# A change to a kernel

A Trainium2 kernel in Tile for eight cores. Each change is traced through the code before it is run; then its result is given, and at the end why.

## The inputs

From the reference program:

~~~python
kernel_name = 'mk_macaron_d1_jaxref_r8_677331'
~~~

The reference program's inputs, by name, type and shape, before any split over the cores:

~~~text
L0_attn_x: bfloat16 [4, 512, 256]
L0_attn_w_qkv: bfloat16 [768, 256]
L0_attn_b_qkv: bfloat16 [768]
L0_attn_w_out: bfloat16 [256, 256]
L0_attn_b_out: bfloat16 [256]
L0_ffn_Wr: bfloat16 [256, 12]
L0_ffn_br: bfloat16 [12]
L0_ffn_w1: bfloat16 [12, 256, 640]
L0_ffn_b1: bfloat16 [12, 640]
L0_ffn_w2: bfloat16 [12, 640, 256]
L0_ffn_b2: bfloat16 [12, 256]
L0_ffn_Wp1: bfloat16 [256, 128]
L0_ffn_bp1: bfloat16 [128]
L0_ffn_Wp2: bfloat16 [128, 1]
L0_ffn_bp2: bfloat16 [1]
~~~

## The kernel

This version passes the check below.

~~~python
import math
from contextlib import ExitStack
import ml_dtypes
import numpy as np
import concourse.bass as bass
import concourse.tile as tile
from concourse import mybir
from concourse.replica_groups import CoreAddress, get_dma_mask_from_physical, logical_to_physical_core_id
F32 = mybir.dt.float32
BF = mybir.dt.bfloat16
F16 = mybir.dt.float16
I32 = mybir.dt.int32
ACT = mybir.ActivationFunctionType
ALU = mybir.AluOpType
AX = mybir.AxisListType
ENG = mybir.EngineType
E, I, D, H = 12, 640, 256, 16
NI = I // 128
NB = 6
GROUPS = [list(range(8))]
def input_shard_spec():
    return {"L0_attn_x": (("core_a", "core_b"), "hbm", None)}
def _tables():
    bf = ml_dtypes.bfloat16
    start = 2.0 ** (-2.0 ** (-(math.log2(H) - 3)))
    slopes = np.array([start ** (i + 1) for i in range(H)], dtype=np.float32)
    lam = np.exp(-slopes.astype(np.float64))
    pos = np.arange(128)
    diff = pos[None, :] - pos[:, None]
    causal = np.where(diff >= 0, lam[:, None, None] ** np.maximum(diff, 0), 0.0)
    mask = np.zeros((128, 4, 4, 128))
    qdec = np.zeros((128, 2, 256))
    ldec = np.zeros((128, 2))
    for h in range(H):
        m, j, r = h // 8, (h % 8) // 2, h % 2
        mask[:, j, 2 * m + r, :] = causal[h]
        p0 = 16 * (h % 8)
        qdec[p0 : p0 + 16, m, :] = lam[h] ** (np.arange(256) + 1.0)[None, :]
        ldec[p0 : p0 + 16, m] = lam[h] ** 128
    kdec = lam[None, :] ** (127.0 - pos[:, None])
    diag = np.kron(np.eye(8), np.ones((16, 1)))
    par = np.stack([(pos // 16) % 2 == 0, (pos // 16) % 2 == 1], 1)
    slot = pos[:, None] + 128.0 * np.arange(NB)[None, :]
    return {
        "f32": np.concatenate([np.eye(128), slot, kdec, ldec, diag, par], 1).astype(np.float32),
        "b16": np.concatenate([np.eye(128), diff > 0, np.tile(np.arange(256.0) + 1, (128, 1)), pos[:, None] + 1, pos[:, None] + 129], 1).astype(bf),
        "row": np.tile(np.arange(768.0), (128, 1)).astype(np.float16),
        "mask": mask.reshape(128, 2048).astype(bf),
        "qdec": qdec.reshape(128, 512).astype(bf),
        "half": np.stack([np.full((128, 1), float(r % 2)) for r in range(8)]).astype(np.float32),
    }
def kernel(tc, ins, outs):
    nc = tc.nc
    out = outs[0]
    es = ExitStack()
    const = es.enter_context(tc.sbuf_pool(name="const", bufs=1))
    work = es.enter_context(tc.sbuf_pool(name="work", bufs=2))
    hpool = es.enter_context(tc.sbuf_pool(name="hp", bufs=3))
    psum = es.enter_context(tc.psum_pool(name="psum", bufs=1))
    banks = [psum.tile([128, 512], F32, name=f"bank{i}") for i in range(8)]
    turn = [0]
    def ps():
        turn[0] = (turn[0] + 1) % 8
        return banks[turn[0]]
    tabs = {k: nc.inline_tensor(v, name="tab_" + k) for k, v in _tables().items()}
    nc.scalar.preload_act_table_set("natural_log_exp_and_others")
    es.enter_context(tc.manual_schedule(engines={ENG.PE, ENG.Activation, ENG.DVE, ENG.SP}))
    xin = const.tile([128, 2, D], BF, name="xin")
    nc.sync.dma_start(out=xin[:], in_=ins["L0_attn_x"][0].rearrange("(t p) d -> p t d", p=128))
    tf = const.tile([128, 162], F32, name="tf")
    nc.sync.dma_start(out=tf[:], in_=tabs["f32"][:, :])
    ident, slot, kdec, ldec, diag, par = tf[:, 0:128], tf[:, 128:134], tf[:, 134:150], tf[:, 150:152], tf[:, 152:160], tf[:, 160:162]
    tb = const.tile([128, 514], BF, name="tb")
    nc.scalar.dma_start(out=tb[:], in_=tabs["b16"][:, :])
    identb, tri, iota, tok = tb[:, 0:128], tb[:, 128:256], tb[:, 256:512], tb[:, 512:514]
    wr = const.tile([128, 2, E], BF, name="wr")
    nc.scalar.dma_start(out=wr[:], in_=ins["L0_ffn_Wr"][:, :].rearrange("(k p) e -> p k e", p=128))
    brt = const.tile([128, E], BF, name="brt")
    nc.gpsimd.dma_start(out=brt[:], in_=ins["L0_ffn_br"][:].partition_broadcast(128))
    bpad = const.tile([128, I + D], BF, name="bpad")
    nc.vector.memset(bpad[:], 0.0)
    nc.scalar.dma_start(out=bpad[0:E, 0:I], in_=ins["L0_ffn_b1"][:, :])
    nc.scalar.dma_start(out=bpad[0:E, I:], in_=ins["L0_ffn_b2"][:, :])
    rows = const.tile([128, 768], F16, name="rows")
    brow = const.tile([128, 1024], BF, name="brow")
    esel = const.tile([128, E, 256], BF, name="esel")
    for e in range(E):
        nc.gpsimd.tensor_copy(esel[:, e, :], ident[:, e : e + 1].to_broadcast([128, 256]))
    nc.gpsimd.memset(brow[:], 0.0)
    w1, w2 = [], []
    for e in range(E):
        a = const.tile([128, 2, I], BF, name=f"w1_{e}")
        b = const.tile([128, NI, D], BF, name=f"w2_{e}")
        nc.sync.dma_start(out=a[:], in_=ins["L0_ffn_w1"][e].rearrange("(k p) i -> p k i", p=128))
        nc.sync.dma_start(out=b[:], in_=ins["L0_ffn_w2"][e].rearrange("(k p) d -> p k d", p=128))
        if e == 0:
            nc.sync.dma_start(out=rows[:], in_=tabs["row"][:, :])
        w1.append(a)
        w2.append(b)
    wp1 = const.tile([128, 2, 128], BF, name="wp1")
    nc.sync.dma_start(out=wp1[:], in_=ins["L0_ffn_Wp1"][:, :].rearrange("(k p) f -> p k f", p=128))
    pb = const.tile([128, 3], BF, name="pb")
    nc.sync.dma_start(out=pb[:, 0:1], in_=ins["L0_ffn_bp1"][:].rearrange("(p o) -> p o", o=1))
    nc.sync.dma_start(out=pb[:, 1:2], in_=ins["L0_ffn_Wp2"][:, :])
    nc.sync.dma_start(out=pb[:, 2:3], in_=ins["L0_ffn_bp2"][:].partition_broadcast(128))
    wqkv = const.tile([128, 6, D], BF, name="wqkv")
    nc.sync.dma_start(out=wqkv[:], in_=ins["L0_attn_w_qkv"][:, :].rearrange("(k p) d -> p k d", p=128))
    wo = const.tile([128, 2, D], BF, name="wo")
    nc.sync.dma_start(out=wo[:], in_=ins["L0_attn_w_out"][:, :].rearrange("(k p) d -> p k d", p=128))
    nc.sync.dma_start(out=brow[0:1, 0:768], in_=ins["L0_attn_b_qkv"][:].rearrange("(o f) -> o f", o=1))
    nc.sync.dma_start(out=brow[0:1, 768:1024], in_=ins["L0_attn_b_out"][:].rearrange("(o f) -> o f", o=1))
    qdec = const.tile([128, 2, 256], BF, name="qdec")
    nc.sync.dma_start(out=qdec[:], in_=tabs["qdec"][:, :].rearrange("p (a b) -> p a b", a=2))
    mask = const.tile([128, 4, 512], BF, name="mask")
    nc.sync.dma_start(out=mask[:], in_=tabs["mask"][:, :].rearrange("p (a b) -> p a b", a=4))
    pid = nc.gpsimd.partition_id()
    half = const.tile([128, 1], F32, name="half")
    nc.gpsimd.dma_start(out=half[:], in_=tabs["half"][bass.ds(pid, 1), :, :].rearrange("o p f -> p (o f)"))
    pidv = nc.vector.partition_id()
    base = (pidv // 2) * 2
    basep = (nc.tensor.partition_id() // 2) * 2
    full = const.tile([128, 8, 2 * D], BF, name="full")
    nc.gpsimd.memset(full[:], 0.0)
    onesb = const.tile([128, 128], BF, name="onesb")
    nc.vector.memset(onesb[:], 1.0)
    epsb = const.tile([128, 1], F32, name="epsb")
    nc.vector.memset(epsb[:], 1e-5)
    for b in (6, 7):
        nc.vector.memset(banks[b][:], 0.0)
    def xchg(dst, src):
        with tc.collective(replica_groups=GROUPS, shared_outs=[dst[:]], sems=1) as cc:
            inc = cc.remote_dma_broadcast_einops(dst[:], src, remote_sem=cc.sems[0], repeat="R p f -> S p R f")
            cc.wait_inc(cc.sems[0], inc, acquire=[dst[:]])
    def stats(xt, produce=None, second=None):
        st = work.tile([128, 2, 6], F32, name="lnst")
        mv = work.tile([128, 2, 2], F32, name="lnmv")
        for t in range(2):
            if produce:
                produce(t)
            nc.vector.bn_stats(st[:, t, :], xt[:, t, :])
        for t in range(2):
            nc.vector.bn_aggr(mv[:, t, :], st[:, t, :])
        rstd = work.tile([128, 2], F32, name="rstd")
        nc.scalar.activation(rstd[:], mv[:, :, 1], ACT.Ln, bias=epsb[:])
        nc.scalar.activation(rstd[:], rstd[:], ACT.Exp, scale=-0.5)
        if second:
            second()
        nm = work.tile([128, 2], F32, name="nm")
        nc.vector.scalar_tensor_tensor(nm[:], mv[:, :, 0], -1.0, rstd[:], ALU.mult, ALU.mult)
        return mv, rstd, nm
    def normalize(xt, mv, rstd, nm, split, name="xn"):
        xn = work.tile([128, 2, D], BF, name=name)
        for t in range(2):
            if split and t == 0:
                nc.vector.tensor_scalar(xn[:, t, :], xt[:, t, :], mv[:, t, 0:1], rstd[:, t : t + 1], ALU.subtract, ALU.mult)
            else:
                nc.scalar.activation(xn[:, t, :], xt[:, t, :], ACT.Identity, bias=nm[:, t : t + 1], scale=rstd[:, t : t + 1])
        return xn
    pw = ps()
    for k in range(2):
        nc.tensor.matmul(pw[:, 0:E], onesb[:], wr[:, k, :], start=k == 0, stop=k == 1)
    wsum = const.tile([128, E], F32, name="wsum")
    nc.vector.tensor_copy(wsum[:], pw[:, 0:E])
    def warm(n, bank):
        for _ in range(n):
            nc.tensor.matmul(banks[bank][:], onesb[:], esel[:, 0:2, :].rearrange("p a c -> p (a c)"), start=True, stop=True)
    def ffn(xt, exact, name, during, after, st):
        parts = [work.tile([128, 2, D], BF, name="xhi")]
        if not exact:
            parts.append(work.tile([128, 2, D], BF, name="xlo"))
        hs = []
        for t in range(2):
            bank = ps()
            pt = bank[:].bitcast(BF) if exact else bank[:]
            for k in range(2):
                nc.tensor.transpose(pt[:, k * 128 : k * 128 + 128], xt[:, t, k * 128 : k * 128 + 128], identb if exact else ident)
            src = pt[:, 0:256].rearrange("p (k c) -> p k c", k=2)
            nc.scalar.copy(parts[0][:, :, t * 128 : t * 128 + 128], src)
            hs.append(src)
        mv, rstd, nm = st()
        if exact:
            br = const.tile([128, E], F32, name="br")
            nc.vector.tensor_copy(br[:], brt[:])
            gp["br"] = br
        xn = normalize(xt, mv, rstd, nm, False)
        if not exact:
            for t in range(2):
                c = slice(t * 128, t * 128 + 128)
                nc.vector.tensor_tensor(parts[1][:, :, c], hs[t], parts[0][:, :, c], ALU.subtract)
        shift = work.tile([128, 2, E], F32, name="shift")
        for t in range(2):
            nc.vector.scalar_tensor_tensor(shift[:, t, :], wsum[:], nm[:, t : t + 1], gp["br"][:], ALU.mult, ALU.add)
        pl = ps()
        for t in range(2):
            n = 0
            for part in parts:
                for k in range(2):
                    nc.tensor.matmul(pl[:, t * E : t * E + E], part[:, k, t * 128 : t * 128 + 128], wr[:, k, :],
                                     start=n == 0, stop=n == 2 * len(parts) - 1)
                    n += 1
        warm(2, 7)
        lg = work.tile([128, 2, E], F32, name="lg")
        mx = work.tile([128, 2, 8], F32, name="mx")
        mk = work.tile([128, 2, E], BF, name="mk")
        for t in range(2):
            nc.vector.scalar_tensor_tensor(lg[:, t, :], pl[:, t * E : t * E + E], rstd[:, t : t + 1], shift[:, t, :], ALU.mult, ALU.add)
        for t in range(2):
            nc.vector.max(mx[:, t, :], lg[:, t, :])
        nc.vector.tensor_tensor(mk[:], lg[:], mx[:, :, 2:3].to_broadcast([128, 2, E]), ALU.is_ge)
        pr = banks[6]
        nc.tensor.matmul(pr[:, 24:36], onesb[:], mk[:, 0, :], start=True, stop=False)
        nc.tensor.matmul(pr[:, 24:36], onesb[:], mk[:, 1, :], start=False, stop=True)
        nc.tensor.matmul(pr[:, 0:12], tri, mk[:, 0, :], start=True, stop=True)
        nc.tensor.matmul(pr[:, 12:24], tri, mk[:, 1, :], start=True, stop=False)
        nc.tensor.matmul(pr[:, 12:24], onesb[:], mk[:, 0, :], start=False, stop=True)
        warm(1, 7)
        iv = work.tile([128, 2 * E], I32, name="iv")
        nc.vector.tensor_scalar(iv[0:1, 0:E], pr[0:1, 24:36], 1.0, None, ALU.max)
        pos1 = work.tile([128, 2, E], F32, name="pos1")
        rank = pr[:, 0:24].rearrange("p (t e) -> p t e", t=2)
        nc.vector.scalar_tensor_tensor(pos1[:], rank, 1.0, mk[:], ALU.add, ALU.mult)
        def w(ap, eng, e, two=False):
            return ap.shape_from_register(eng.shape_register(e + (E if two else 0)))
        Yt = const.tile([128, 2, 1024], BF, name="Yt")
        S, X, h = {}, {}, {}
        def onehot(e):
            S[e] = hpool.tile([128, 2, 256], BF, name="S")
            for t in range(2):
                o, i = (S[e][:, t, :], iota) if e < 2 else (w(S[e][:, t, :], nc.vector, e), w(iota, nc.vector, e))
                nc.vector.tensor_scalar(o, i, pos1[:, t, e : e + 1], None, ALU.is_equal)
        def gather(e):
            g = banks[5]
            for k in range(2):
                for t in range(2):
                    nc.tensor.matmul(w(g[:, k * 256 : k * 256 + 256], nc.tensor, e), xn[:, t, k * 128 : k * 128 + 128],
                                     w(S[e][:, t, :], nc.tensor, e), start=t == 0, stop=t == 1)
            X[e] = hpool.tile([128, 2, 256], BF, name="X")
            nc.vector.tensor_copy(w(X[e][:], nc.vector, e, True), w(g[:].rearrange("p (k c) -> p k c", k=2), nc.vector, e, True))
        def up(e):
            h[e] = hpool.tile([128, NI, 256], BF, name="h")
            for i in range(NI):
                bank = banks[4] if i == 4 else banks[e % 2 + 2 * (i // 2)]
                c = (e % 2 if i == 4 else i % 2) * 256
                o = w(bank[:, c : c + 256], nc.tensor, e)
                for k in range(2):
                    nc.tensor.matmul(o, w1[e][:, k, i * 128 : i * 128 + 128], w(X[e][:, k, :], nc.tensor, e), start=k == 0, stop=False)
                nc.tensor.matmul(o, bpad[:, i * 128 : i * 128 + 128], w(esel[:, e, :], nc.tensor, e), start=False, stop=True)
                if i == 1:
                    nc.scalar.activation(w(h[e][:, 0:2, :], nc.scalar, e, True),
                                         w(bank[:].rearrange("p (k c) -> p k c", k=2), nc.scalar, e, True), ACT.Relu)
                elif i == 3:
                    nc.vector.tensor_scalar(w(h[e][:, 2:4, :], nc.vector, e, True),
                                            w(bank[:].rearrange("p (k c) -> p k c", k=2), nc.vector, e, True), 0.0, None, ALU.max)
                elif i == 4:
                    nc.scalar.activation(w(h[e][:, 4, :], nc.scalar, e), w(bank[:, c : c + 256], nc.scalar, e), ACT.Relu)
        def down(e):
            y = banks[6 + e % 2]
            for k in range(2):
                if e == E - 1:
                    y = banks[7 - k]
                o = w(y[:, k * 256 : k * 256 + 256], nc.tensor, e)
                for i in range(NI):
                    nc.tensor.matmul(o, w2[e][:, i, k * 128 : k * 128 + 128], w(h[e][:, i, :], nc.tensor, e), start=i == 0, stop=False)
                nc.tensor.matmul(o, bpad[:, I + k * 128 : I + k * 128 + 128], w(esel[:, e, :], nc.tensor, e), start=False, stop=True)
            if e == E - 1:
                flip(2)
                flip(3)
                for k in range(2):
                    nc.scalar.copy(Yt[:, k, bass.ds(offr[e], 256)], banks[7 - k][:, k * 256 : k * 256 + 256])
                return
            nc.scalar.copy(Yt[:, :, bass.ds(offr[e], 256)], y[:].rearrange("p (k c) -> p k c", k=2))
        why = "counts of a 0/1 mask over the 256 tokens of the core, clamped to 1..256"
        why2 = "exclusive prefix sums of counts that add up to 768"
        def shapes(eng, et, both):
            _, cnt = nc.values_load_multi_w_load_instructions(iv[0:1, 0:E], engines=[et], min_val=1, max_val=256,
                                                              skip_runtime_bounds_check_because=why)
            one, two, row = eng.to_reg(1), eng.to_reg(2), eng.to_reg(256)
            for g0 in range(0, E, 4):
                eng.move_shape([eng.shape_register(e) for e in range(g0, g0 + 4)],
                               [[(one, cnt[e]), (one, one), (one, one), (one, one)] for e in range(g0, g0 + 4)])
                if both:
                    eng.move_shape([eng.shape_register(E + e) for e in range(g0, g0 + 4)],
                                   [[(one, cnt[e]), (row, two), (one, one), (one, one)] for e in range(g0, g0 + 4)])
        onehot(0)
        onehot(1)
        shapes(nc.tensor, ENG.PE, False)
        shapes(nc.vector, ENG.DVE, True)
        shapes(nc.scalar, ENG.Activation, True)
        gather(0)
        off = work.tile([128, 16 + E], F32, name="off")
        tmp = work.tile([128, 16 + E], F32, name="offb")
        nc.vector.memset(off[:, 0:17], 0.0)
        nc.vector.memset(tmp[:, 0:16], 0.0)
        nc.vector.tensor_copy(off[:, 17 : 16 + E], pr[:, 24:35])
        src, dst = off, tmp
        for sh in (1, 2, 4, 8):
            nc.vector.tensor_tensor(dst[:, 16:], src[:, 16:], src[:, 16 - sh : 16 + E - sh], ALU.add)
            src, dst = dst, src
        offs = src[:, 16:]
        nc.vector.tensor_copy(iv[0:1, E:], offs[0:1, :])
        _, offr = nc.values_load_multi_w_load_instructions(iv[0:1, E:], engines=[ENG.Activation], min_val=0, max_val=768,
                                                           skip_runtime_bounds_check_because=why2)
        up(0)
        mine = work.tile([128, 2 * E], F32, name="mine")
        nc.vector.tensor_copy(mine[:, E:], pr[:, 24:36])
        ex = work.tile([128, 2, E], F32, name="ex")
        nc.vector.tensor_tensor(ex[:], lg[:], mx[:, :, 0:1].to_broadcast([128, 2, E]), ALU.subtract)
        nc.scalar.activation(ex[:], ex[:], ACT.Exp)
        gather(1)
        onehot(2)
        z = work.tile([128, 2, 1], F32, name="z")
        nc.vector.reduce_sum(z[:], ex[:], axis=AX.X)
        nc.vector.reciprocal(z[:], z[:])
        q = work.tile([128, 2, E], F32, name="q")
        nc.vector.scalar_tensor_tensor(q[:], ex[:], 1.0, z[:].to_broadcast([128, 2, E]), ALU.subtract, ALU.mult)
        nc.scalar.activation(q[:], q[:], ACT.Exp)
        up(1)
        gather(2)
        onehot(3)
        nc.vector.tensor_tensor(q[:], q[:], mk[:], ALU.mult)
        s = work.tile([128, 2, 1], F32, name="s")
        nc.vector.reduce_sum(s[:], q[:], axis=AX.X)
        nc.vector.reciprocal(s[:], s[:])
        nc.vector.tensor_tensor(q[:], q[:], s[:].to_broadcast([128, 2, E]), ALU.mult)
        ehl = work.tile([128, 2, 2, E], BF, name="ehl")
        nc.vector.tensor_copy(ehl[:, 0], q[:])
        nc.vector.tensor_tensor(ehl[:, 1], q[:], ehl[:, 0], ALU.subtract)
        down(0)
        up(2)
        gather(3)
        onehot(4)
        pe = banks[6]
        for n in range(4):
            nc.tensor.matmul(pe[:, 0:E], onesb[:], ehl[:, n // 2, n % 2, :], start=n == 0, stop=n == 3)
        nc.vector.tensor_copy(mine[:, 0:E], pe[:, 0:E])
        down(1)
        every = const.tile([128, 8, 2 * E], F32, name="every_" + name)
        xchg(every, mine[:])
        after()
        pm1 = work.tile([128, 2, E], F32, name="pm1")
        nc.vector.tensor_tensor(pm1[:], offs.rearrange("p (o e) -> p o e", o=1).to_broadcast([128, 2, E]), mk[:], ALU.mult)
        nc.vector.tensor_tensor(pm1[:], pm1[:], pos1[:], ALU.add)
        top = work.tile([128, 2, 8], F32, name="top")
        for t in range(2):
            nc.vector.max(top[:, t, :], pm1[:, t, :])
        nc.vector.tensor_scalar(top[:, :, 0:3], top[:, :, 0:3], 1.0, None, ALU.subtract)
        ST = const.tile([128, NB, 256], BF, name="ST")
        hots = {}
        def hot(n):
            t, k = n // 3, n % 3
            hots[n] = const.tile([128, 768], BF, name=f"hot{n}")
            nc.vector.tensor_scalar(hots[n][:], rows[:], top[:, t, k : k + 1], None, ALU.is_equal)
        rt = work.tile([128, NB], F32, name="rt")
        def rowtok():
            pt = banks[5]
            for b in range(NB):
                for n in range(6):
                    nc.tensor.matmul(pt[:, b : b + 1], hots[n][:, b * 128 : b * 128 + 128], tok[:, n // 3 : n // 3 + 1],
                                     start=n == 0, stop=n == 5)
            nc.vector.tensor_copy(rt[:], pt[:, 0:NB])
        def scatter_cols(b):
            nc.vector.tensor_scalar(ST[:, b, :], iota, rt[:, b : b + 1], None, ALU.is_equal)
        ws = work.tile([128, NB], F32, name="ws")
        def rowweights():
            tot = work.tile([128, 2 * E], F32, name="tot")
            nc.vector.tensor_reduce(tot[:], every[:].rearrange("p r f -> p f r"), op=ALU.add, axis=AX.X)
            yield
            nc.vector.tensor_scalar(tot[:, E:], tot[:, E:], 1.0, None, ALU.max)
            yield
            nc.vector.reciprocal(tot[:, E:], tot[:, E:])
            yield
            we = work.tile([128, E + 1], F32, name="we")
            nc.vector.memset(we[:, 0:1], 0.0)
            nc.vector.scalar_tensor_tensor(we[:, 1:], tot[:, 0:E], 0.5, tot[:, E:], ALU.mult, ALU.mult)
            yield
            dw = work.tile([128, E], F32, name="dw")
            nc.vector.tensor_tensor(dw[:], we[:, 1:], we[:, 0:E], ALU.subtract)
            stp = work.tile([128, NB, E], F32, name="stp")
            nc.vector.tensor_tensor(stp[:], slot.rearrange("p (b o) -> p b o", o=1).to_broadcast([128, NB, E]),
                                    offs.rearrange("p (o e) -> p o e", o=1).to_broadcast([128, NB, E]), ALU.is_ge)
            yield
            nc.vector.tensor_tensor(stp[:], stp[:], dw[:].rearrange("p (o e) -> p o e", o=1).to_broadcast([128, NB, E]), ALU.mult)
            yield
            nc.vector.tensor_reduce(ws[:], stp[:], op=ALU.add, axis=AX.X)
            yield
        po, pp = banks[5], banks[4]
        Y = const.tile([128, NB, 256], BF, name="Y")
        def flip(b):
            pt = banks[(0, 2, 1, 3, 0, 2)[b]][:].bitcast(BF)
            for k in range(2):
                nc.tensor.transpose(pt[:, k * 128 : k * 128 + 128], Yt[:, k, b * 128 : b * 128 + 128], identb)
            if b % 2:
                nc.scalar.activation(Y[:, b, :], pt[:, 0:256], ACT.Copy, scale=ws[:, b : b + 1])
            else:
                nc.vector.tensor_scalar(Y[:, b, :], pt[:, 0:256], ws[:, b : b + 1], None, ALU.mult)
        def scatter(b):
            for t in range(2):
                nc.tensor.matmul(po[:, t * 256 : t * 256 + 256], ST[:, b, t * 128 : t * 128 + 128], Y[:, b, :],
                                 start=b == 0 and t == 0 and not exact, stop=b == NB - 1, skip_group_check=True)
        weights = rowweights()
        for e in range(2, E):
            if e + 1 < E:
                up(e + 1)
            if e + 2 < E:
                gather(e + 2)
            if e + 3 < E:
                onehot(e + 3)
            if exact and e >= E - 2:
                warm(2, 5)
            if e == E - 2:
                flip(0)
                flip(1)
            down(e)
            if e < 8:
                hot(e - 2)
            if e == 8:
                rowtok()
            if 5 <= e < 9:
                next(weights, None)
                if e > 5:
                    next(weights, None)
            if e >= 9:
                scatter_cols(2 * e - 18)
                scatter_cols(2 * e - 17)
        if exact:
            for t in range(2):
                nc.tensor.matmul(po[:, t * 256 : t * 256 + 256], identb, xt[:, t, :], start=t == 0, stop=False, skip_group_check=True)
        for b in range(2):
            scatter(b)
        during(0)
        flip(4)
        flip(5)
        during(1)
        for b in range(2, 4):
            scatter(b)
        for k in range(2):
            for b in range(NB):
                nc.tensor.matmul(pp[:, k : k + 1], Y[:, b, k * 128 : k * 128 + 128], onesb[:, 0:1], start=b == 0, stop=b == NB - 1)
        for b in range(4, NB):
            scatter(b)
        pm = work.tile([128, 2, 2], BF, name="pm")
        nc.vector.tensor_copy(pm[:, 0, :], pp[:, 0:2])
        nc.vector.tensor_tensor(pm[:, 1, :], pp[:, 0:2], pm[:, 0, :], ALU.subtract)
        pall = const.tile([128, 8, 4], BF, name="pall_" + name)
        xchg(pall, pm[:].rearrange("p a k -> p (a k)"))
        turn[0] = 5
        pu = banks[4]
        def gate():
            warm(2 if exact else 4, 3)
            for n in range(8):
                nc.tensor.matmul(pu[:, 0:1], wp1[:, n % 2, :], pall[:, bass.ds(basep + n // 4, 1), n % 4 : n % 4 + 1].rearrange("p r f -> p (r f)"),
                                 start=n == 0, stop=n == 7)
            u = work.tile([128, 1], F32, name="u")
            nc.scalar.activation(u[:], pu[:, 0:1], ACT.Relu, bias=gp["bp1"][:], scale=1.0 / 256)
            warm(1, 3)
            nc.tensor.matmul(pu[:, 8:9], gp["wp2"][:], u[:], start=True, stop=True)
        during(2, po, gate)
        return po, pu[:, 8:9]
    gp = {}
    def prep_gate():
        gp["wp2"] = const.tile([128, 128], F32, name="wp2")
        nc.vector.tensor_copy(gp["wp2"][:], pb[:, 1:2].to_broadcast([128, 128]))
        gp["bp1"] = const.tile([128, 1], F32, name="bp1")
        nc.vector.tensor_copy(gp["bp1"][:], pb[:, 0:1])
        gp["zthr"] = const.tile([128, 1], F32, name="zthr")
        nc.vector.tensor_scalar(gp["zthr"][:], pb[:, 2:3], -1.0, math.log(0.7 / 0.3), ALU.mult, ALU.add)
    wT = const.tile([128, 2, 768], BF, name="wT")
    woT = const.tile([128, 2, D], BF, name="woT")
    kh = const.tile([128, 2, H, 32], BF, name="kh")
    vp = const.tile([128, 2, H, 32], BF, name="vp")
    sa = const.tile([128, 2, 8, 16], BF, name="sa")
    sb = const.tile([128, 2, 8, 16], BF, name="sb")
    dh = const.tile([128, 8], F32, name="dh")
    bq = const.tile([128, 4], F32, name="bq")
    x8 = const.tile([128, 2, D], F32, name="x8")
    xb = const.tile([128, 2, D], F32, name="xb")
    spec = {}
    sel = const.tile([128, 2, 128], BF, name="sel")
    ga = const.tile([128, 2], F32, name="ga")
    bkr = const.tile([128, 2, 2], F32, name="bkr")
    onerow = const.tile([128, 256], BF, name="onerow")
    def prep_early():
        nc.gpsimd.memset(onerow[:], 0.0)
        nc.gpsimd.memset(onerow[0:1, :], 1.0)
        nc.gpsimd.memset(kh[:], 0.0)
        nc.gpsimd.memset(vp[:], 0.0)
        nc.scalar.activation(x8[:], xin[:], ACT.Copy, scale=0.8)
    def prep_pair(pair, bank, eng):
        pt = banks[bank][:].bitcast(BF)
        for m in range(2):
            for k in range(2):
                nc.tensor.transpose(pt[:, (k * 2 + m) * 128 : (k * 2 + m) * 128 + 128],
                                    wqkv[:, 2 * pair + m, k * 128 : k * 128 + 128], identb)
        eng(wT[:, :, pair * 256 : pair * 256 + 256], pt[:, 0:512].rearrange("p (k c) -> p k c", k=2))
    def prep_bias():
        pc = banks[6]
        for n in range(4):
            nc.tensor.matmul(pc[:, n : n + 1], brow[:, n * 128 : n * 128 + 128], onerow[:, 0:1], start=True, stop=True)
        nc.vector.tensor_copy(bq[:], pc[:, 0:4])
        for r in range(2):
            nc.vector.tensor_scalar(bkr[:, :, r], bq[:, 2:4], par[:, r : r + 1], None, ALU.mult)
    def tail(stage, po=None, gate=None):
        if stage == 0:
            prep_gate()
            nc.vector.tensor_scalar(dh[:], diag, half[:], None, ALU.mult)
        elif stage == 1:
            prep_pair(0, 6, nc.scalar.copy)
            prep_pair(1, 7, nc.vector.tensor_copy)
        else:
            prep_pair(2, 0, nc.scalar.copy)
            def pick():
                warm(5, 3)
                z = banks[4][:, 8:9]
                for n, op in enumerate((ALU.is_le, ALU.is_gt)):
                    nc.vector.scalar_tensor_tensor(sel[:, n, :], z.to_broadcast([128, 128]), gp["zthr"][:], identb, op, ALU.mult)
                nc.vector.tensor_scalar(ga[:, 0:1], z, gp["zthr"][:], 0.8, ALU.is_gt, ALU.mult)
                nc.vector.tensor_scalar(ga[:, 1:2], ga[:, 0:1], -1.0, 1.0, ALU.mult, ALU.add)
            pv = po[:].rearrange("p (t d) -> p t d", t=2)
            sa_ = stats(pv, second=lambda: [nc.vector.scalar_tensor_tensor(xb[:, t, :], pv[:, t, :], 0.2, x8[:, t, :], ALU.mult, ALU.add) for t in range(2)])
            gate()
            spec["a"] = normalize(pv, *sa_, False, "xna")
            spec["b"] = normalize(xb, *stats(xb, second=pick), True, "xnb")
    def prep_out():
        pt = ps()[:].bitcast(BF)
        for m in range(2):
            for k in range(2):
                nc.tensor.transpose(pt[:, (k * 2 + m) * 128 : (k * 2 + m) * 128 + 128], wo[:, m, k * 128 : k * 128 + 128], identb)
        nc.scalar.copy(woT[:], pt[:, 0:512].rearrange("p (k c) -> p k c", k=2))
    def attention(po1, z):
        hi = work.tile([128, 2, D], BF, name="xhi")
        for k in range(2):
            pt = ps()
            for t in range(2):
                for n, v in enumerate("ab"):
                    nc.tensor.matmul(pt[:, t * 128 : t * 128 + 128], spec[v][:, t, k * 128 : k * 128 + 128], sel[:, n, :], start=n == 0, stop=n == 1)
            if k:
                nc.scalar.copy(hi[:, k, :], pt[:, 0:256])
            else:
                nc.vector.tensor_copy(hi[:, k, :], pt[:, 0:256])
        prep_bias()
        qT = const.tile([128, 2, 256], BF, name="qT")
        kT = const.tile([128, 2, 2, 256], BF, name="kT")
        qd = const.tile([128, 2, 256], BF, name="qd")
        qd1 = const.tile([128, 2, 128], BF, name="qd1")
        pqk = [ps(), ps()]
        for m in range(2):
            for w_ in range(2):
                for k in range(2):
                    nc.tensor.matmul(pqk[m][:, w_ * 256 : w_ * 256 + 256], wT[:, k, w_ * 256 + m * 128 : w_ * 256 + m * 128 + 128],
                                     hi[:, k, :], start=k == 0, stop=k == 1)
        pkv = [ps(), ps()]
        for v in (1, 0):
            for t in range(2):
                c = t * 256
                nc.tensor.matmul(pkv[v][:, c : c + 256], onerow[:, 0:128], brow[:, 256 + v * 256 : 512 + v * 256], start=True, stop=False)
                for k in range(2):
                    nc.tensor.matmul(pkv[v][:, c : c + 256], hi[:, k, t * 128 : t * 128 + 128], wT[:, k, 256 + v * 256 : 512 + v * 256],
                                     start=False, stop=k == 1)
        nc.scalar.activation(qT[:, 0, :], pqk[0][:, 0:256], ACT.Identity, bias=bq[:, 0:1])
        for r in range(2):
            nc.scalar.activation(kT[:, 0, r, :], pqk[0][:, 256:512], ACT.Identity, bias=bkr[:, 0, r : r + 1], scale=par[:, r : r + 1])
        nc.vector.tensor_scalar(qT[:, 1, :], pqk[1][:, 0:256], bq[:, 1:2], None, ALU.add)
        for r in range(2):
            nc.vector.tensor_scalar(kT[:, 1, r, :], pqk[1][:, 256:512], bq[:, 3:4], par[:, r : r + 1], ALU.add, ALU.mult)
        for r in range(2):
            def head(ap):
                return ap.rearrange("p (t h d) -> p t h d", t=2, h=H)[:, :, r::2, :]
            nc.scalar.copy(vp[:, :, r::2, 16 * r : 16 * r + 16], head(pkv[1][:]))
            nc.vector.tensor_tensor(kh[:, :, r::2, 16 * r : 16 * r + 16], head(pkv[0][:]),
                                    kdec[:, r::2].rearrange("p (t h o) -> p t h o", t=1, o=1).to_broadcast([128, 2, 8, 16]), ALU.mult)
        nc.gpsimd.tensor_tensor(qd1[:], qT[:, :, 128:256], qdec[:, :, 0:128], ALU.mult)
        nc.gpsimd.tensor_tensor(qd[:], qT[:], qdec[:], ALU.mult)
        sc = const.tile([128, 2, 4, 4, 128], BF, name="sc")
        raw = const.tile([128, 5, 512], BF, name="raw")
        nr = [0]
        def scores(t, js):
            for j in js:
                pS = ps()
                for m in range(2):
                    for r in range(2):
                        c = (2 * m + r) * 128
                        nc.tensor.matmul(pS[:, c : c + 128], kT[32 * j : 32 * j + 32, m, r, t * 128 : t * 128 + 128],
                                         qT[32 * j : 32 * j + 32, m, t * 128 : t * 128 + 128], start=True, stop=True)
                d_ = sc[:, t, j, :, :].rearrange("p i s -> p (i s)")
                n = nr[0]
                if (t * 4 + j) not in (0, 3, 6):
                    nc.scalar.copy(raw[:, n, :], pS[:])
                    (nc.gpsimd if n in (0, 2) else nc.vector).tensor_tensor(d_, raw[:, n, :], mask[:, j, :], ALU.mult)
                    nr[0] += 1
                else:
                    nc.vector.tensor_tensor(d_, pS[:], mask[:, j, :], ALU.mult)
        pv = ps()
        for t in range(2):
            for m in range(2):
                for r in range(2):
                    for j in range(4):
                        c = (t * 2 + m) * 16
                        h = 8 * m + 2 * j + r
                        nc.tensor.matmul(pv[32 * j : 32 * j + 32, c : c + 16], kh[:, t, h, :], vp[:, t, h, 16 * r : 16 * r + 16],
                                         start=t == 0 and m == 0 and r == 0, stop=r == 1, skip_group_check=True)
        kv = work.tile([128, 2, 2, 16], F32, name="kv")
        nc.vector.tensor_copy(kv[:].rearrange("p t m d -> p (t m d)"), pv[:, 0:64])
        ls = work.tile([128, 2, 16], F32, name="ls")
        nc.vector.tensor_tensor(ls[:], kv[:, 0], ldec.rearrange("p (m o) -> p m o", o=1).to_broadcast([128, 2, 16]), ALU.mult)
        lsb = work.tile([128, 2, 16], BF, name="lsb")
        nc.vector.tensor_tensor(lsb[:], ls[:], kv[:, 1], ALU.add)
        lall = const.tile([128, 8, 32], BF, name="lall")
        xchg(lall, lsb[:].rearrange("p m d -> p (m d)"))
        for t in range(2):
            nc.scalar.activation(x1[:, t, :], xin[:, t, :], ACT.Copy, scale=ga[:, 0:1])
        for t in range(2):
            nc.vector.scalar_tensor_tensor(x1[:, t, :], po1[:, t * 256 : t * 256 + 256], ga[:, 1:2], x1[:, t, :], ALU.mult, ALU.add)
        ps()
        scores(0, range(4))
        nc.vector.tensor_tensor(sb[:], kv[:, 0].rearrange("p m (o d) -> p m o d", o=1).to_broadcast([128, 2, 8, 16]),
                                diag.rearrange("p (a j o) -> p a j o", a=1, o=1).to_broadcast([128, 2, 8, 16]), ALU.mult)
        scores(1, range(4))
        prep_out()
        po = ps()
        oT = const.tile([128, 2, 256], BF, name="oT")
        for t in range(2):
            for j in range(4):
                for m in range(2):
                    for r in range(2):
                        c = m * 256 + t * 128
                        nc.tensor.matmul(po[32 * j : 32 * j + 32, c : c + 128], vp[:, t, 8 * m + 2 * j + r, :], sc[:, t, j, 2 * m + r, :],
                                         start=t == 0 and m == 0 and r == 0, stop=False, skip_group_check=True)
        for m in range(2):
            nc.tensor.matmul(po[:, m * 256 + 128 : m * 256 + 256], sb[:, m].rearrange("p j d -> p (j d)"), qd1[:, m, :],
                             start=False, stop=False, skip_group_check=True)
        nc.vector.tensor_tensor(sa[:], lall[:, bass.ds(base, 1), :].rearrange("p r (m o d) -> p (r m) o d", m=2, o=1).to_broadcast([128, 2, 8, 16]),
                                dh[:].rearrange("p (a j o) -> p a j o", a=1, o=1).to_broadcast([128, 2, 8, 16]), ALU.mult)
        for m in range(2):
            nc.tensor.matmul(po[:, m * 256 : m * 256 + 256], sa[:, m].rearrange("p j d -> p (j d)"), qd[:, m, :],
                             start=False, stop=True, skip_group_check=True)
        pw = [ps(), ps()]
        for t in range(2):
            src = po[:].rearrange("p (m t s) -> p m t s", m=2, t=2)[:, :, t, :]
            (nc.vector.tensor_copy if t else nc.scalar.copy)(oT[:, :, t * 128 : t * 128 + 128], src)
            nc.tensor.matmul(pw[t][:, 0:256], onerow[:, 0:128], brow[:, 768:1024], start=True, stop=False)
        for t in range(2):
            for m in range(2):
                nc.tensor.matmul(pw[t][:, 0:256], oT[:, m, t * 128 : t * 128 + 128], woT[:, m, :], start=False, stop=m == 1)
        return pw
    x1 = const.tile([128, 2, D], F32, name="x1")
    x2 = const.tile([128, 2, D], F32, name="x2")
    pw = attention(*ffn(xin, True, "a", tail, prep_early, lambda: stats(xin)))
    def residual(t):
        nc.vector.tensor_tensor(x2[:, t, :], pw[t][:, 0:256], x1[:, t, :], ALU.add)
    pre = stats(x2, residual)
    po, z = ffn(x2, False, "b", lambda stage, po=None, gate=None: gate and gate(), lambda: None, lambda: pre)
    g = work.tile([128, 1], F32, name="g")
    nc.vector.tensor_scalar(g[:], z, gp["zthr"][:], -0.8, ALU.is_gt, ALU.mult)
    nc.vector.tensor_scalar(g[:], g[:], 1.0, None, ALU.add)
    x3 = const.tile([128, 2, D], BF, name="x3")
    for t in range(2):
        nc.vector.scalar_tensor_tensor(x3[:, t, :], po[:, t * 256 : t * 256 + 256], g[:], x2[:, t, :], ALU.mult, ALU.add)
    src = x3[:].rearrange("p t d -> p (t d)")
    with tc.collective(replica_groups=GROUPS, shared_outs=[full[:]], sems=1) as cc:
        for arm in tc.SwitchCoreId([ENG.Pool], n=128):
            r = arm.logical % 8
            chip = arm.logical - r
            p0 = logical_to_physical_core_id(chip, 0)
            if r:
                to = CoreAddress.from_physical(p0)
                cc.remote_dma(full[:, r, :], src, remote_sem=cc.sems[0], pid=to.pnc, routing_id=to.rid,
                              dma_engine_mask=get_dma_mask_from_physical(arm.pa.phys, p0))
            else:
                total = sum(get_dma_mask_from_physical(logical_to_physical_core_id(chip + q, 0), p0).bit_count() for q in range(1, 8))
                cc.wait_entry_barrier(synchronizes=[full[:]])
                cc.wait_inc(cc.sems[0], total, acquire=[full[:]])
    res = out[:, :, :].rearrange("b (h t p) d -> p (b h) t d", h=2, t=2)
    nc.sync.dma_start(out=res[:, 0:1], in_=x3[:].rearrange("p (o t) d -> p o t d", o=1))
    nc.sync.dma_start(out=res[:, 1:8], in_=full[:, 1:8].rearrange("p r (t d) -> p r t d", t=2))
    es.close()
~~~

## The check

Each version is built for the chip and then run in the instruction-level simulator with its race detector on. The run must end, and the outputs must be finite and agree with the reference within bounds. A version can fail by a data race, a semaphore race, a deadlock, NaN or inf, wrong values, a read of memory that it has not written, or a refusal by the build. The simulator fills memory that was never written with NaN and refuses most reads of bytes that still belong to an earlier tile. Tile gives a tile its slot at its first write; tiles of one tag take their slots in the order in which the code first writes them, while other ready work may be reordered; a deadlock over slots is found when the kernel is built.

## Change 1, to the kernel above

~~~diff
--- before.py
+++ after.py
@@ -119,8 +119,8 @@
     pidv = nc.vector.partition_id()
     base = (pidv // 2) * 2
     basep = (nc.tensor.partition_id() // 2) * 2
-    full = const.tile([128, 8, 2 * D], BF, name="full")
-    nc.gpsimd.memset(full[:], 0.0)
+    near = const.tile([128, 3, 4 * D], BF, name="near")
+    far = const.tile([128, 4, 4 * D], BF, name="far")
     onesb = const.tile([128, 128], BF, name="onesb")
     nc.vector.memset(onesb[:], 1.0)
     epsb = const.tile([128, 1], F32, name="epsb")
@@ -256,8 +256,8 @@
         def down(e):
             y = banks[6 + e % 2]
             for k in range(2):
-                if e == E - 1:
-                    y = banks[7 - k]
+                if e == E - 1 and k:
+                    y = banks[4]
                 o = w(y[:, k * 256 : k * 256 + 256], nc.tensor, e)
                 for i in range(NI):
                     nc.tensor.matmul(o, w2[e][:, i, k * 128 : k * 128 + 128], w(h[e][:, i, :], nc.tensor, e), start=i == 0, stop=False)
@@ -266,7 +266,7 @@
                 flip(2)
                 flip(3)
                 for k in range(2):
-                    nc.scalar.copy(Yt[:, k, bass.ds(offr[e], 256)], banks[7 - k][:, k * 256 : k * 256 + 256])
+                    nc.scalar.copy(Yt[:, k, bass.ds(offr[e], 256)], banks[4 if k else 7][:, k * 256 : k * 256 + 256])
                 return
             nc.scalar.copy(Yt[:, :, bass.ds(offr[e], 256)], y[:].rearrange("p (k c) -> p k c", k=2))
         why = "counts of a 0/1 mask over the 256 tokens of the core, clamped to 1..256"
@@ -433,15 +433,18 @@
         during(1)
         for b in range(2, 4):
             scatter(b)
-        for k in range(2):
-            for b in range(NB):
-                nc.tensor.matmul(pp[:, k : k + 1], Y[:, b, k * 128 : k * 128 + 128], onesb[:, 0:1], start=b == 0, stop=b == NB - 1)
+        for b in range(NB):
+            for k in range(2):
+                nc.tensor.matmul(pp[:, k : k + 1], Y[:, b, k * 128 : k * 128 + 128], onesb[:, 0:1],
+                                 start=b == 0 and k == 0, stop=b == NB - 1, skip_group_check=True)
         for b in range(4, NB):
             scatter(b)
         pm = work.tile([128, 2, 2], BF, name="pm")
         nc.vector.tensor_copy(pm[:, 0, :], pp[:, 0:2])
         nc.vector.tensor_tensor(pm[:, 1, :], pp[:, 0:2], pm[:, 0, :], ALU.subtract)
-        pall = const.tile([128, 8, 4], BF, name="pall_" + name)
+        if not exact:
+            return po, pm
+        pall = const.tile([128, 8, 4], BF, name="pall")
         xchg(pall, pm[:].rearrange("p a k -> p (a k)"))
         turn[0] = 5
         pu = banks[4]
@@ -484,6 +487,8 @@
         nc.gpsimd.memset(onerow[0:1, :], 1.0)
         nc.gpsimd.memset(kh[:], 0.0)
         nc.gpsimd.memset(vp[:], 0.0)
+        nc.gpsimd.memset(near[:], 0.0)
+        nc.gpsimd.memset(far[:], 0.0)
         nc.scalar.activation(x8[:], xin[:], ACT.Copy, scale=0.8)
     def prep_pair(pair, bank, eng):
         pt = banks[bank][:].bitcast(BF)
@@ -648,28 +653,48 @@
     def residual(t):
         nc.vector.tensor_tensor(x2[:, t, :], pw[t][:, 0:256], x1[:, t, :], ALU.add)
     pre = stats(x2, residual)
-    po, z = ffn(x2, False, "b", lambda stage, po=None, gate=None: gate and gate(), lambda: None, lambda: pre)
-    g = work.tile([128, 1], F32, name="g")
-    nc.vector.tensor_scalar(g[:], z, gp["zthr"][:], -0.8, ALU.is_gt, ALU.mult)
-    nc.vector.tensor_scalar(g[:], g[:], 1.0, None, ALU.add)
-    x3 = const.tile([128, 2, D], BF, name="x3")
-    for t in range(2):
-        nc.vector.scalar_tensor_tensor(x3[:, t, :], po[:, t * 256 : t * 256 + 256], g[:], x2[:, t, :], ALU.mult, ALU.add)
-    src = x3[:].rearrange("p t d -> p (t d)")
-    with tc.collective(replica_groups=GROUPS, shared_outs=[full[:]], sems=1) as cc:
+    po, pm = ffn(x2, False, "b", lambda *a: None, lambda: None, lambda: pre)
+    pall = const.tile([128, 8, 4], BF, name="pallb")
+    cand = const.tile([128, 2, 2, D], BF, name="cand")
+    with tc.collective(replica_groups=GROUPS, shared_outs=[pall[:], near[:], far[:]], sems=3) as cc:
+        sp_, sn, sf = cc.sems
+        inc = cc.remote_dma_broadcast_einops(pall[:], pm[:].rearrange("p a k -> p (a k)"), remote_sem=sp_, repeat="R p f -> S p R f")
+        for t in range(2):
+            for v, c in enumerate((1.0, 0.2)):
+                nc.vector.scalar_tensor_tensor(cand[:, t, v, :], po[:, t * 256 : t * 256 + 256], c, x2[:, t, :], ALU.mult, ALU.add)
+        src = cand[:].rearrange("p t v d -> p (t v d)")
         for arm in tc.SwitchCoreId([ENG.Pool], n=128):
             r = arm.logical % 8
             chip = arm.logical - r
             p0 = logical_to_physical_core_id(chip, 0)
             if r:
                 to = CoreAddress.from_physical(p0)
-                cc.remote_dma(full[:, r, :], src, remote_sem=cc.sems[0], pid=to.pnc, routing_id=to.rid,
+                cc.remote_dma(near[:, r - 1, :] if r < 4 else far[:, r - 4, :], src, remote_sem=sn if r < 4 else sf, pid=to.pnc, routing_id=to.rid,
                               dma_engine_mask=get_dma_mask_from_physical(arm.pa.phys, p0))
             else:
-                total = sum(get_dma_mask_from_physical(logical_to_physical_core_id(chip + q, 0), p0).bit_count() for q in range(1, 8))
-                cc.wait_entry_barrier(synchronizes=[full[:]])
-                cc.wait_inc(cc.sems[0], total, acquire=[full[:]])
-    res = out[:, :, :].rearrange("b (h t p) d -> p (b h) t d", h=2, t=2)
-    nc.sync.dma_start(out=res[:, 0:1], in_=x3[:].rearrange("p (o t) d -> p o t d", o=1))
-    nc.sync.dma_start(out=res[:, 1:8], in_=full[:, 1:8].rearrange("p r (t d) -> p r t d", t=2))
+                for sem, dst, q0 in ((sn, near, 1), (sf, far, 4)):
+                    total = sum(get_dma_mask_from_physical(logical_to_physical_core_id(chip + q, 0), p0).bit_count() for q in range(q0, 4 if q0 < 4 else 8))
+                    cc.wait_inc(sem, total, acquire=[dst[:]])
+        cc.wait_inc(sp_, inc, acquire=[pall[:]])
+    warm(4, 3)
+    pu = banks[4]
+    for n in range(8):
+        nc.tensor.matmul(pu[:, 0:4], wp1[:, n % 2, :], pall[:, n // 4 :: 2, n % 4], start=n == 0, stop=n == 7)
+    u = work.tile([128, 4], F32, name="u4")
+    nc.scalar.activation(u[:], pu[:, 0:4], ACT.Relu, bias=gp["bp1"][:], scale=1.0 / 256)
+    nc.tensor.matmul(pu[:, 8:12], gp["wp2"][:], u[:], start=True, stop=True)
+    open_ = work.tile([128, 4], I32, name="gi")
+    nc.vector.tensor_scalar(open_[:], pu[:, 8:12], gp["zthr"][:], None, ALU.is_gt)
+    _, gv = nc.values_load_multi_w_load_instructions(open_[0:1, :], engines=[ENG.SP, ENG.Activation], min_val=0, max_val=1,
+                                                     skip_runtime_bounds_check_because="results of a comparison")
+    res = out[:, :, :].rearrange("b (h t p) d -> p (b h t) d", h=2, t=2)
+    def store(eng, r0, r1, src, k):
+        eng.dma_start(out=res[:, 2 * r0 : 2 * r1], in_=src[:, :, bass.ds(gv[k], 1), :].rearrange("p q v d -> p (q v) d"))
+    def rows_of(ap):
+        return ap.rearrange("p r (t v d) -> p (r t) v d", t=2, v=2)
+    store(nc.sync, 0, 1, cand[:], 0)
+    store(nc.scalar, 1, 2, rows_of(near[:, 0:1]), 0)
+    store(nc.sync, 2, 4, rows_of(near[:, 1:3]), 1)
+    store(nc.scalar, 4, 6, rows_of(far[:, 0:2]), 2)
+    store(nc.sync, 6, 8, rows_of(far[:, 2:4]), 3)
     es.close()
~~~

### Trace

1. The diff, hunk by hunk.
 - `full` and its memset go; `near` [128,3,1024] and `far` [128,4,1024] BF arrive.
 - `down(11)`: the `k=1` half moves from bank 6 to bank 4, and the matching `nc.scalar.copy` reads bank 4.
 - `pp` (bank 4): the loops swap and only the first matmul has `start`.
 - For `exact=False`, `ffn` returns `po, pm` early; the tag `pall_a` becomes `pall`.
 - `prep_early` gains memsets of `near` and `far`.
 - The ending: one collective with three semaphores, `cand`, a gate for four pairs, and stores chosen by a register.

2. `down(11)`, the addresses. For `e=11`, `y = banks[6 + e % 2]` is bank 7. At `k=0` columns 0:256 of bank 7 are used. At `k=1`, `y = banks[4]`, with columns 256:512. The copy reads `banks[4 if k else 7][:, k * 256 : k * 256 + 256]`, so the banks and columns agree. Does the new group destroy a live `up(11)` result? `up(11)` with `i == 4` also uses bank 4 at `c=256`, and ScalarE drains it into `h[11][:, 4, :]`, which the matmuls with `i=4` read. The first matmul, `i=0`, writes the same columns, so Tile tracks its write-after-read against that drain. No live value is lost.

3. `down(11)`, the width. The matmul output is `o = w(y[:, k * 256 : k * 256 + 256], nc.tensor, e)`, and the shape register gives it `cnt[11]` columns. The copy has no `w(...)`: it reads all 256 columns. So columns 256+cnt[11] to 511 of bank 4 are read beyond the group's output. Who wrote them? The passing version read banks 7 and 6 here, and `for b in (6, 7): nc.vector.memset(banks[b][:], 0.0)` covers both in full. Bank 4 is not in that tuple.

4. Every write to bank 4 before this point in the first `ffn`, counting `ps()` from `turn=[0]`: `pw` is bank 1, the two transpose banks are 2 and 3, and `pl` is bank 4, with columns 0:24 only. `up(e)` with `i == 4` writes columns 0:cnt for even `e` and 256:256+cnt for odd `e`, again through `w(...)`. The `warm` calls so far go to bank 7 and, for `e >= 10`, bank 5. `gather` and `rowtok` use bank 5. The flips use banks 0, 2, 1 and 3. `pp` and `pu` come later. `prep_early` touches no PSUM.
 Thus the high half of bank 4 is written only up to 256 + max(cnt[1], cnt[3], ..., cnt[11]). The twelve counts add up to 768, a mean of 64. One odd expert would have to take all 256 tokens for the half to be covered. With an assumed odd maximum of 100, columns 356 to 511 have never been written.

5. Do the unwritten values reach an output? The copy writes `Yt[:, 1, offr[11] : offr[11]+256]`. Since `offr[11] + cnt[11]` is 768, the unwritten part lands at `Yt` columns 768 and above. `flip(b)` reads up to column 767, for `b=5`. So the output values are not touched. The ScalarE copy itself, however, reads never-written PSUM, which the simulator holds as NaN, and writes NaN into `Yt`. The check counts such a read as a failure, and a NaN on the way is the form it takes. The full memset of banks 6 and 7 has no other evident use: the overhang of every earlier expert is overwritten by the next copies, and only the full-width reads can need it.

6. `pp`. The order is (b=0,k=0) with start, then (b=0,k=1) without. The Trainium skill's PSUM page says `first_mm` clears the bits of the whole 2 KiB bank on the written quadrants, and that a matmul without it overwrites where the bit is clear. Column 1 at `b=0` therefore overwrites, and `b=1..5` add to it. The scatters in between go to bank 5. The sums are right.

7. `near` and `far` memsets. Could a remote write land before the local memset? They stand on GpSimd in `prep_early`, which runs after the first `xchg`. The later `pall`, `lall` and `every_b` exchanges follow, and `shared_outs` names both buffers. The `wait_entry_barrier` line is gone, but every core now sends a broadcast in this collective; how the builder places the entry barrier is not printed, so nothing is concluded from it.

8. Receive side. Ranks 1, 2 and 3 go to `near` 0..2 on `sn`; ranks 4..7 go to `far` 0..3 on `sf`. The totals sum the masks for `q` in 1..3 and 4..7. `sp_` is separate with its own `inc`. Each wait counts only its own senders.

9. Gate. `pall[:, n // 4 :: 2, n % 4]` gives ranks 0,2,4,6 for n<4 and 1,3,5,7 after, four columns each. `wp1[:, n % 2]` matches `k` in the (a k) order. Output columns 0:4 start at `n == 0`. The second matmul has fp32 `wp2` and fp32 `u`. Its start clears bits, not data, and `u` is already taken. `open_` is 0 or 1 in int32; value 1 selects candidate `v=1`, coefficient 0.2, which equals the old 1 - 0.8.

10. Stores. `cand` is [128,2,2,256]; one `v` gives (q v) with step 512 and two rows. For `near`, (r t) merges since 1024 = 2·512. `res` merges (b h t) at 128 rows each. Rank pairs 0/1, 2/3, 4/5 and 6/7 use `gv` 0, 1, 2 and 3. Each store matches its pair. Space grows by about 9 KiB while the large tensors stay well short of the limit.

11. Weighing. The ending traces clean. The fault met first is in the first `ffn`: the full-width ScalarE copy from bank 4, whose high columns nothing has written or zeroed. It occurs on every schedule unless an odd expert holds every token. Forecast: NaN shows up on the way, at that copy. A pass remains possible if only outputs are inspected, because the NaN stays in unread `Yt` columns. A report worded as an unwritten read is the near alternative.

Verdict before the run: it produces NaN or inf (chance of passing: 36 in 100).

### Result

The version read memory that it had not written, or went out of bounds.

~~~text
concourse.bass_interp.WorkerFailure: Worker process crashed during simulation: 1 (exit code 1), 2 (exit code 1), 3 (exit code 1), 4 (exit code 1), 5 (exit code 1), 6 (exit code 1), 7 (exit code 1)
Worker 1 raised RuntimeError: Attempt to read data for psum tensor bank4_110 (id: 5) accessed memory that's partially uninitialized
(The other workers' errors are in this exception's `raised`, and on stderr.)
~~~

## Trying a fix

Steps 3 to 5 found this fault: the message's psum tensor bank4_110 is `banks[4]`, whose high half the full-width ScalarE copy in `down(11)` reads beyond `cnt[11]` columns. The repair must initialise bank 4 in full, as the memset loop does for banks 6 and 7.

~~~diff
--- before.py
+++ after.py
@@ -126,5 +126,5 @@
     epsb = const.tile([128, 1], F32, name="epsb")
     nc.vector.memset(epsb[:], 1e-5)
-    for b in (6, 7):
+    for b in (4, 6, 7):
         nc.vector.memset(banks[b][:], 0.0)
     def xchg(dst, src):
~~~

The memset gives every column of bank 4 a finite value before the first matmul there, so the full-width copy reads only written memory; its overhang still lands beyond `Yt` column 767 and stays unused. The memset precedes all users of the bank and adds no tile or space. The remaining risk is the new ending, which the first failure may have hidden: the removed entry barrier line, the three semaphores and the stores with register offsets. Its trace holds, so a pass is likely. Chance of passing: 82 in 100.

The patched version passed the check.

The run confirms that the memset ends the refused read and that the new ending passes; it does not test a chip, as the patched version was not run on one. The patch only quiets the check: the surplus columns are still copied and never used. It gives up nothing of the change. "The repair must initialise bank 4 in full" is false: zeroing columns 256:512 covers this copy.

## Why change 1 failed

The deciding rule is in the check's own list: a version can fail by a read of memory that it has not written, and a ScalarE copy's read of it fails whether or not the value is used. Before the change the `k=1` copy read bank 6, which `for b in (6, 7)` had zeroed in full. A chip would copy stale PSUM into unused columns of `Yt`, with no effect on the output (not run).

The trace in hindsight. The place was forecast rightly, but the form, NaN, was not: the run stopped at the read. Steps 3 and 4 decided it by comparing written with read widths on bank 4.

Step 5, "a NaN on the way is the form it takes", is false: the message is an uninitialized PSUM read. Step 11 allows a pass "if only outputs are inspected"; the check's list rules that condition out, since it also fails a read of unwritten memory.

Step 10, "grows by about 9 KiB", is false: `near` 6144, `far` 8192 and `cand` 2048 add 16384 bytes; `full` 8192 and `x3` 1024 leave, so the growth is 7168 bytes, 7 KiB per partition with the small tiles left out.

Step 6, "The scatters in between go to bank 5", misplaces them: the code has scatters before and after the `pp` loops and none between their matmuls; its result for `pp` stands.

Step 7 left the missing `wait_entry_barrier` open. The patched version passes without that line, so the simulator accepts it.

To carry over. When a matmul with a runtime width moves to another PSUM bank, compare the columns its reader takes with every earlier write to that bank, initial memsets included, even if the surplus values are never used.
